# A change to a kernel

A Trainium2 kernel in raw Bass for eight cores. Each change is traced through the code before it is run; then its result is given, and at the end why.

## The inputs

From the reference program:

~~~python
kernel_name = 'mk_prb_d1_jaxref_1024_b3e958'
def setup_inputs(seed: int = 0):
    np.random.seed(seed)
    _w = jnp.asarray
    def _L0_attn_setup():
        import jax, jax.numpy as jnp
        import numpy as np
        EMBED_DIM = 1024
        NUM_HEADS = 16
        HEAD_DIM = EMBED_DIM // NUM_HEADS
        key = jax.random.key(seed)
        k1, k2, k3 = jax.random.split(key, 3)
        B, S, E = (2, 2048, EMBED_DIM)
        x = jax.random.normal(k1, (B, S, E), dtype=jnp.float32)
        w_qkv = jax.random.normal(k2, (3 * E, E), dtype=jnp.float32) * (1.0 / np.sqrt(E))
        w_out = jax.random.normal(k3, (E, E), dtype=jnp.float32) * (1.0 / np.sqrt(E))
        return {'x': x, 'w_qkv': w_qkv, 'w_out': w_out}
    _L0_attn_in = _L0_attn_setup()
    def _L0_ffn_setup():
        import jax, jax.numpy as jnp
        import numpy as np
        B, S, D, H, E, K = (4, 2048, 1024, 4096, 4, 2)
        key = jax.random.key(seed)
        ks = jax.random.split(key, 7)
        s1 = 1.0 / np.sqrt(D)
        s2 = 1.0 / np.sqrt(H)
        return {'x': jax.random.normal(ks[0], (B, S, D), jnp.float32), 'w1': jax.random.uniform(ks[1], (E, D, H), jnp.float32, -s1, s1), 'b1': jax.random.uniform(ks[2], (E, H), jnp.float32, -s1, s1), 'w2': jax.random.uniform(ks[3], (E, H, D), jnp.float32, -s2, s2), 'b2': jax.random.uniform(ks[4], (E, D), jnp.float32, -s2, s2), 'wr': jax.random.uniform(ks[5], (D, E), jnp.float32, -s1, s1), 'br': jax.random.uniform(ks[6], (E,), jnp.float32, -s1, s1)}
    _L0_ffn_in = _L0_ffn_setup()
    _d = {
        "L0_attn_x": _L0_attn_in["x"],
        "L0_attn_w_qkv": _L0_attn_in["w_qkv"],
        "L0_attn_w_out": _L0_attn_in["w_out"],
        "L0_ffn_w1": _L0_ffn_in["w1"],
        "L0_ffn_b1": _L0_ffn_in["b1"],
        "L0_ffn_w2": _L0_ffn_in["w2"],
        "L0_ffn_b2": _L0_ffn_in["b2"],
        "L0_ffn_wr": _L0_ffn_in["wr"],
        "L0_ffn_br": _L0_ffn_in["br"],
    }
    _x0 = _d["L0_attn_x"]
    _d["L0_attn_x"] = jax.random.normal(jax.random.fold_in(jax.random.key(seed), 1), (8, 2048, 1024), dtype=_x0.dtype)
    del _x0
    return _d
~~~

## The kernel

This version passes the check below. Parts that the changes do not touch are left out, as marked.

~~~python
import contextlib
import numpy as np
import concourse.bass as bass
import concourse.mybir as mybir
from concourse.bass_utils import run_bass_kernel_spmd
F32 = mybir.dt.float32
BF16 = mybir.dt.bfloat16
I32 = mybir.dt.int32
AF = mybir.ActivationFunctionType
ALU = mybir.AluOpType
AX = mybir.AxisListType
S = 2048
D = 1024
NE = 4
HID = 4096
NTS = 16
NDC = 8
NPAIR = 8
CAP = 1088
NT = 8
XS = 1152
NQT = 8
STEPS = [(hp, qt, s) for hp in range(NPAIR) for qt in range(NQT) for s in range(qt + 1)]
N_ST = len(STEPS)
PER_PAIR = N_ST // NPAIR
def is_last(i):
    return STEPS[i][2] == STEPS[i][1]
def is_first(i):
    return STEPS[i][2] == 0
def blocks_of(i):
    hp, qt, s = STEPS[i]
    return (2 * s, 256), (2 * s + 1, 128 if s == qt else 256)
def step_cost(i):
    return 0.9 if is_last(i) else 1.0
LAST_N = np.cumsum([is_last(i) for i in range(N_ST)]).tolist()
LOG_PIECES = [(ts, k) for ts in range(NTS) for k in range(NE)]
ROUTE = ("logits", "max", "cmp", "mask", "gate", "gate2", "gate3")
LATE = ("cum", "slot", "slot2", "high", "low", "scr", "B0", "B1", "B2", "B3", "B4",
        "A0a", "A0b", "A1a", "A1b", "A2a", "A2b", "A3a", "A3b")
N_LOG = 3 * len(LOG_PIECES) - 2
STEP_LATE = N_LOG + 11
NP = 6
P_MOVE = (198, 252)
I_GATHER = 234
def tile_groups():
    order = []
    for ts in range(NTS):
        order.append(("v", 0, ts))
        if ts % 4 == 3:
            order += [("k", 0, ts // 4), ("q", 0, ts // 4)]
    n_front = len(order)
    size = {"k": 8, "q": 8, "v": 8, "o": 8, "rank": 1, "list": 16, "x": 4}
    due, free = {}, {}
    for hp in range(1, NPAIR):
        for tt in range(4):
            due[("k", hp, tt)] = PER_PAIR * hp + tt * (2 * tt + 1) + 2 * tt
            due[("q", hp, tt)] = PER_PAIR * hp + tt * (2 * tt + 1)
            free[("k", hp, tt)] = free[("q", hp, tt)] = PER_PAIR * (hp - 1) - 2
    for ts in range(NTS):
        n = ts // 2
        due[("v", 1, ts)] = 4 * PER_PAIR + n * (n + 1) // 2 + n + 4
        free[("v", 1, ts)] = 0
    todo = sorted(due, key=lambda g: (due[g], g[0], g[2]))
    total = 8 * len(todo) + 72
    all_ = sum(step_cost(k) for k in range(N_ST))
    done, at, soon, now = {}, [None, 0], [], [0]
    n_qk, n_a, n_b, n_c = [[0] * (N_ST // 2 + 1) for _ in range(4)]
    def pull(n):
        got, end = 0, False
        while n > 0 and not end:
            if at[0] is None:
                ready = [x for x in todo if free[x] <= now[0]]
                if soon and not (ready and due[ready[0]] <= now[0] + 9):
                    g = soon.pop(0)
                else:
                    if not ready:
                        break
                    g = ready[0]
                    todo.remove(g)
                at[0], at[1] = g, 0
                order.append(g)
            at[1] += 1
            n, got = n - 1, got + 1
            if at[1] == size[at[0][0]]:
                done[at[0]] = now[0]
                at[0] = None
                end = True
        return got, end
    def need(step):
        late = [g for g in todo if due[g] <= step]
        left = size[at[0][0]] - at[1] if at[0] else 0
        return 8 * len(late) + left if late or at[0] and due.get(at[0], 999) <= step else 0
    pops, cum, n_list = 0, 0.0, 0
    for j in range(N_ST // 2 + 1):
        i = 2 * j
        now[0] = i
        while need(i + 3):
            got, _ = pull(1)
            n_qk[j] += got
            pops += got
        cum += sum(step_cost(k) for k in (i, i + 1) if k < N_ST)
        if i == N_LOG + 6:
            soon.append(("rank",))
            pops -= 1
        if i >= STEP_LATE + len(LATE) and n_list < NE:
            soon.append(("list", n_list))
            n_list += 1
            pops -= 16
        for b in range(3):
            if i == I_GATHER + 8 * b + 10:
                soon += [("x", t, half) for t in range(3 * b, 3 * b + 3) for half in range(2)]
                pops -= 24
        for k in (i - 8, i - 7):
            if k >= 7 * PER_PAIR and is_last(k) and STEPS[k][1] % 2 == 1:
                q = STEPS[k][1] // 2
                for ts in range(4 * q, 4 * q + 4):
                    for half in range(2):
                        todo.append(("o", ts, half))
                        due[todo[-1]], free[todo[-1]] = 999, 0
        want = max(0, int(round(total * min(1.0, cum / all_))) - pops, need(i + 7))
        if i >= 2 and is_first(i - 2) and not is_last(i - 2):
            n_a[j], _ = pull(want)
        elif i >= 2 and is_last(i - 2) or soon and soon[0][0] == "x" and at[0] is None:
            n_b[j], _ = pull(want)
        n_c[j], _ = pull(max(want - n_a[j] - n_b[j], 4 if soon and soon[0][0] == "x" else 0))
        pops += n_a[j] + n_b[j] + n_c[j]
    n_loop = len(order)
    todo += [("o", ts, half) for ts in range(NTS) for half in range(2)
             if ("o", ts, half) not in done and ("o", ts, half) not in todo and ("o", ts, half) != at[0]]
    for g in todo:
        free[g] = 0
    while todo or at[0]:
        pull(1)
    return order, size, n_front, n_loop, n_qk, n_a, n_b, n_c, done
ORDER, SIZE, N_FRONT, N_LOOP, N_QK, N_A, N_B, N_C, DONE_AT = tile_groups()
PLACE = {g: n for n, g in enumerate(ORDER)}
def kq_done(hp):
    gs = [(x, hp, tt) for x in "kq" for tt in range(4)]
    return max(DONE_AT.get(g, -2) for g in gs) + 2, max(PLACE[g] for g in gs)
BANK = {g: (0, 1, 5, 6)[n % 4] if n < N_FRONT else 0 if n < N_LOOP else (2, 3, 4, 0)[(n - N_LOOP) % 4]
        for n, g in enumerate(ORDER)}
def on_act(g):
    return g[0] == "v" and g[1] == 0 or g[0] == "o" and g[2] == 1 and PLACE[g] >= N_LOOP
def before_in_bank(n):
    same = [p for p in range(n) if BANK[ORDER[p]] == BANK[ORDER[n]]]
    return same[-1] if same else -1
EV_ACT = np.cumsum([on_act(g) for g in ORDER]).tolist()
EV_DVE = np.cumsum([not on_act(g) for g in ORDER]).tolist()
def finished(start, n):
    out, pos = [], 0
    for g in ORDER[N_FRONT:]:
        pos += SIZE[g[0]]
        if start < pos <= start + n:
            out.append(g)
    return out, start + n
def rows_done(j):
    start = sum(N_QK[:j]) + sum(N_A[:j]) + sum(N_B[:j]) + sum(N_C[:j])
    out, _ = finished(start, N_QK[j] + N_A[j] + N_B[j] + N_C[j])
    return [g[1] for g in out if g[0] == "o" and g[2] == 1]
def build_nc():
    nc = bass.Bass("TRN2", target_bir_lowering=False)
    x_h = nc.dram_tensor("x", [S, D], F32, kind="ExternalInput")
    wqk_h = nc.dram_tensor("wqk", [NPAIR, 128, 2048], F32, kind="ExternalInput")
    wv_h = nc.dram_tensor("wv", [2, 128, 4096], F32, kind="ExternalInput")
    wo_h = nc.dram_tensor("wo", [128, 8192], F32, kind="ExternalInput")
    w1_h = nc.dram_tensor("w1", [NE, D, HID], F32, kind="ExternalInput")
    b1_h = nc.dram_tensor("b1t", [128, 128], F32, kind="ExternalInput")
    w2_h = nc.dram_tensor("w2", [NE, HID, D], F32, kind="ExternalInput")
    b2_h = nc.dram_tensor("b2", [NE, D], F32, kind="ExternalInput")
    wr_h = nc.dram_tensor("wrt", [NE, D], F32, kind="ExternalInput")
    br_h = nc.dram_tensor("br", [NE], F32, kind="ExternalInput")
    y_h = nc.dram_tensor("y", [S, D], F32, kind="ExternalOutput")
    xn_h = nc.dram_tensor("xn_tm", [S, D], BF16, kind="Internal")
    crow_h = nc.dram_tensor("crow", [NE, D], F32, kind="Internal")
    y2 = y_h.ap().rearrange("n (h d) -> (n h) d", h=2)
    base = (nc.sbuf_base + 31) // 32 * 32
    def at(name, shape, dt, off):
        return nc.alloc_sbuf_tensor_at(name, shape, dt, offset=base + off)
    top = [0]
    def small(name, shape, dt=F32):
        size = 2 if dt == BF16 else 4
        for s in shape[1:]:
            size *= s
        t = at(name, shape, dt, top[0])
        top[0] += (size + 31) // 32 * 32
        return t
# ... lines 187 to 227 left out
    high = small("high", [128, 64])
    low = small("low", [128, 64])
# ... lines 230 to 241 left out
    SMALL = 10304
# ... lines 243 to 245 left out
    o_g = o_v + 49152
    o_qk = o_g + 8192
# ... lines 248 to 269 left out
    i128 = at("i128", [128, 128], I32, o_xg + 16384)
    amat = [at(f"amat{e}", [128, 2048], BF16, o_wv + 4096 * e) for e in range(NE)]
    bmat = at("bmat", [128, 5120], BF16, o_xg)
    scr = at("scr", [128, 1024], F32, o_xg + 10240)
    lst = at("lst", [128, 320], F32, o_xg + 14336)
    NXT = 12
    xt = [at(f"xt{t}", [128, 1024], F32, o) for t, o in
          enumerate([o_cat + 4096 * t for t in range(8)] + [o_p + 4096 * t for t in range(4)])]
    xnb = [at(f"xnb{i}", [128, 1024], BF16, (o_g if i < 4 else o_qk) + 2048 * i) for i in range(8)]
    xl = [at(f"xl{i}", [128, 1024], F32, o) for i, o in
          enumerate((o_g, o_g + 4096, o_cat + 24576, o_cat + 28672))]
    xr = [at(f"xr{i}", [128, 1024], F32, o) for i, o in enumerate((o_wp, o_wp + 4096, o_g, o_g + 4096))]
    w1b = [at(f"w1b{i}", [128, 4096], BF16, o_xn + 8192 * i) for i in range(4)]
    h_sb = at("h_sb", [128, 16 * CAP], BF16, o_v)
    b2bc = at("b2bc", [128, 1024], F32, o_v + 34816)
    cbc = at("cbc", [128, 1024], F32, o_v + 34816 + 4096)
    cful = at("cful", [128, 1024], F32, o_v + 34816 + 8192)
    yh = at("yh", [128, 512], F32, o_v + 34816 + 12288)
    cp = at("cp", [128, 512], F32, o_p + 16384)
    w2b = [at(f"w2b{i}", [128, 4096], BF16, o_qk + 8192 * i) for i in range(4)]
    yacc = at("yacc", [128, NT * 1024], F32, o_cat)
    xg = [at("xg0", [128, 8 * XS], BF16, o_xg), at("xg1", [128, 8 * XS], BF16, o_wv)]
    xstA = [at(f"xstA{i}", [128, 1024], BF16, o_g + 2048 * i) for i in range(3)]
    NB = 7
    xstB = [at(f"xstB{i}", [128, 1024], BF16, o_wv + 18432 + 2048 * i if i < 3 else o_g + 2048 * (i - 3))
            for i in range(NB)]
    assert o_xg + 18432 <= nc.sbuf_top - base, (o_xg + 18432, nc.sbuf_top - base)
    SC = [nc.alloc_psum_tensor(f"SC{i}", [128, 1024], F32) for i in range(3)]
    PC = nc.alloc_psum_tensor("PC", [128, 512], F32)
    PF = nc.alloc_psum_tensor("PF", [128, 512], F32)
    ACC = PC
    FB = [PF[:], PC[:], SC[0][:, 0:512], SC[0][:, 512:1024], SC[1][:, 0:512],
          SC[2][:, 0:512], SC[2][:, 512:1024]]
    PH = [SC[2][:, 0:512], SC[2][:, 512:1024], PC[:], PF[:]]
    PY = [SC[0][:], SC[1][:]]
    ctx = contextlib.ExitStack()
    def sem(name):
        return ctx.enter_context(nc.semaphore(name))
    s_con, s_b1, s_br, s_wr = sem("consts"), sem("b1"), sem("br"), sem("wr")
    s_x, s_xl = [sem(f"x{t}") for t in range(NXT)], [sem(f"xl{b}") for b in range(4)]
    s_wva, s_wv, s_wq, s_wo = sem("wv0a"), [sem("wv0"), sem("wv1")], [sem("wq0"), sem("wq1")], sem("wo")
    s_mv, s_r = sem("mean_var"), sem("rstd")
    s_xnb, s_xs, s_tin = sem("xnb_made"), [sem(f"xn_stored{b}") for b in range(8)], sem("xn_transposed")
    s_tea = sem("xn_evicted")
    s_g, s_gev, s_gea = sem("group_done"), sem("group_evicted_dve"), sem("group_evicted_act")
    s_lx = sem("logits_of_tile")
    s_qk, s_exp, s_msk, s_av = sem("scores"), sem("exp"), sem("masked"), sem("values")
    s_nb, s_ln, s_rcp, s_cat = sem("acc_copied"), sem("log_sum"), sem("inv_sum"), sem("cat_made")
    s_dif, s_ex, s_msk2, s_lists = sem("gate_dif"), sem("gate_exp"), sem("mask2_made"), sem("list_operands")
    s_idx, s_hp, s_hps, s_hidx = sem("idx_made"), sem("half_made"), sem("half_shifted"), sem("half_idx_made")
    s_xy, s_y0 = sem("x_in_y"), [sem(f"y0_{b}") for b in range(4)]
    s_ga, s_xz = [sem(f"gathA{t}") for t in range(3)], sem("xg_zeroed")
    s_gb, s_tr, s_xe = [sem(f"gathB{t}") for t in range(NB)], sem("rows_transposed"), sem("rows_evicted")
    s_w1, s_w2 = [sem(f"w1_{b}") for b in range(4)], [sem(f"w2_{b}") for b in range(4)]
    s_b2, s_cp, s_crow, s_cbc = sem("b2_row"), sem("cp_made"), sem("crow_stored"), sem("cbc_read")
    s_cful, s_yhf, s_yf = sem("cful_made"), sem("yh_final"), sem("y_final")
    s_h, s_gelu, s_py, s_pye = sem("h_done"), sem("gelu"), sem("py_done"), sem("py_evicted")
    s_sc, s_sch, s_scc = sem("scat"), sem("scat_half"), sem("scat_const")
    mv3 = mv[:].rearrange("p (t c) -> p t c", c=2)
    def v_pair(half, ts):
        return bass.AP(v_sb, ts * 1536 + half * 768, [[NTS * 1536, 128], [192, 4], [128, 2], [1, 64]])
    def p_of(i):
        if i % NP < 4:
            return p_fix[i % NP]
        return p_mov[sum(i >= m for m in P_MOVE)][i % NP - 4]
    class Stage:
        def __init__(self, slot0, chunks, half):
            self.slot0, self.chunks, self.half = slot0, chunks, half
            self.n = len(chunks)
            self.at = [sum(chunks[:k]) for k in range(self.n)]
            self.py = {}
            for step in range(8):
                for t in (["h"] if half else []) + list(range(NT)):
                    self.py[(step, t)] = len(self.py)
        def tile_q(self, e_, t):
            return e_ * 16 + self.slot0 // 128 + t
    main = Stage(0, (364, 364, 360), True)
    rest = Stage(1024, (512, 512), False)
    MAIN_PY = len(main.py)
# ... lines 349 to 351 left out
    def rows_before(first, e_):
        return 9 * (e_ - 1) if first else 27 + 8 * e_
    def turned(f, e_, u, hc):
        t = {1: 0, 2: 1, 3: 2, 4: 3, 5: 4, 6: 5, 7: 6, 12: 7, 13: 8}.get(hc, 9) if u else 9
        return t if e_ < NE - 1 and t < (9 if f else 8) else None
    def sp_b2(s, e_):
        s.dma_start(b2bc[:], bass.AP(b2_h, e_ * D, [[0, 128], [1, D]])).then_inc(s_b2, 16)
    def sp_crow(s, e_):
        s.wait_ge(s_cp, e_ + 1)
        for k in range(2):
            s.dma_start(bass.AP(crow_h, e_ * D + k * 512, [[512, 1], [1, 512]]),
                        cp[64 * k + 63:64 * k + 64, :]).then_inc(s_crow, 16)
        s.wait_ge(s_crow, 32 * (e_ + 1))
        s.dma_start(cbc[:], bass.AP(crow_h, e_ * D, [[0, 128], [1, D]])).then_inc(s_cbc, 16)
    def sp_ffn(s, st):
        f = st.half
        for e_ in range(NE):
            if f:
                sp_crow(s, e_)
                if e_ < NE - 1:
                    s.wait_ge(s_cful, e_ + 1)
                    sp_b2(s, e_ + 1)
            else:
                if e_ > 0:
                    s.wait_ge(s_pye, PY0[f] + st.py[(2 * e_ - 1, NT - 1)] + 1)
                s.dma_start(cbc[:], bass.AP(crow_h, e_ * D, [[0, 128], [1, D]])).then_inc(s_cbc, 16)
    def sp_prog(s):
        for ts in range(NTS):
# ... lines 380 to 389 left out
        for b in range(8):
            s.wait_ge(s_xs[b], 32)
        for ts in range(NTS):
            if ts >= 4:
                s.wait_ge(s_lx, ts - 3)
            s.dma_start(xl[ts % 4][:], x_h.ap()[ts * 128:(ts + 1) * 128, :]).then_inc(s_xl[ts % 4], 16)
        for ts in range(NTS):
            s.wait_ge(s_av, N_LOG + 2 * ts)
            s.dma_start(y_h.ap()[ts * 128:(ts + 1) * 128, :], x_h.ap()[ts * 128:(ts + 1) * 128, :]).then_inc(s_xy, 16)
        s.wait_ge(s_hp, 1)
# ... lines 400 to 407 left out
    def pool_wqk(g, hp):
        g.dma_start(wp[hp % 2][:], wqk_h.ap()[hp]).then_inc(s_wq[hp % 2], 16)
    def pool_wv(g, i):
        g.dma_start(wv[i][:], wv_h.ap()[i]).then_inc(s_wv[i], 16)
    def pool_w1(g, step, b):
        e_, u = divmod(step, 2)
        g.dma_start(w1b[b][:].rearrange("p (dc hh) -> p dc hh", hh=512),
                    w1_h.ap()[e_, :, u * 2048 + b * 512:u * 2048 + (b + 1) * 512]
                    .rearrange("(dc p) hh -> p dc hh", p=128)).then_inc(s_w1[b], 16)
    def pool_w2(g, step, b):
        e_, u = divmod(step, 2)
        r0 = u * 2048 + b * 512
        g.dma_start(w2b[b][:].rearrange("p (hc d2) -> p hc d2", d2=1024),
                    w2_h.ap()[e_, r0:r0 + 512, :].rearrange("(hc p) d2 -> p hc d2", p=128)).then_inc(s_w2[b], 16)
    def pool_gather(g, q, buf, sem_):
        g.indirect_dma_start(buf[:], None, xn_h.ap(), bass.IndirectOffsetOnAxis(idx_sb[:, q:q + 1], 0)
                             ).then_inc(sem_, 16)
    def pool_expert_rows(g, st, e_, ts):
        for t in ts:
            m = rows_before(st.half, e_) + t
            if m >= NB:
                g.wait_ge(s_tr, m - NB + 1)
            pool_gather(g, st.tile_q(e_, t), xstB[m % NB], s_gb[m % NB])
    def pool_scatter(g, q, src, sem_):
        g.indirect_dma_start(y_h.ap(), bass.IndirectOffsetOnAxis(idx_sb[:, q:q + 1], 0), src, None,
                             compute_op=ALU.add).then_inc(sem_, 16)
    def pool_const(g, e_, t):
        q = e_ * 16 + 8 + t
        if t == 0:
            g.indirect_dma_start(y_h.ap(), bass.IndirectOffsetOnAxis(uidx[:, q:q + 1], 0), cful[0:64, :],
                                 None, compute_op=ALU.add).then_inc(s_scc, 16)
        else:
            pool_scatter(g, q, cful[:], s_scc)
# ... lines 441 to 486 left out
    def pool_cat(g, m):
        hp, q = divmod(m, 4)
        g.wait_ge(s_rcp, m + 1)
        o = hp * S + q * 512
        g.tensor_tensor(cat[0:64, o:o + 512], nb[m % 2][0:64, 0:512], rcp[0:64, :], ALU.mult)
        g.tensor_tensor(cat[64:128, o:o + 512], nb[m % 2][64:128, 512:1024], rcp[64:128, :], ALU.mult).then_inc(s_cat)
        g.wait_ge(s_cat, m + 1)
    def pool_add_y(g, ts):
        for half in range(2):
            gr = ("o", ts, half)
            g.wait_ge(s_gea if on_act(gr) else s_gev, (EV_ACT if on_act(gr) else EV_DVE)[PLACE[gr]])
        g.dma_start(y_h.ap()[ts * 128:(ts + 1) * 128, :], xr[ts % 4][:], accum_op=ALU.add
                    ).then_inc(s_y0[ts % 4], 16)
    def pool_prog(g):
# ... lines 501 to 537 left out
                        pattern=[[1, 4], [-1, 4]], channel_multiplier=0)
        g.affine_select(out=tri_bf[:], in_=tri_bf[:], compare_op=ALU.is_ge, fill=0.0,
                        base=0, pattern=[[1, 128]], channel_multiplier=-1).then_inc(s_con)
        for ts in range(NTS):
            if ts == 12:
                pool_wqk(g, 1)
                pool_wv(g, 1)
            g.wait_ge(s_xnb, ts + 1)
            g.dma_start(xn_h.ap()[ts * 128:(ts + 1) * 128, :], xnb[ts % 8][:]).then_inc(s_xs[ts % 8], 16)
        rows = 0
        for i in range(N_ST):
            for k in (i - 7, i - 8):
                if 0 <= k and is_last(k) and STEPS[k][1] % 2 == 1 and k + (8 if STEPS[k][1] == 1 else 7) == i:
                    pool_cat(g, LAST_N[k] // 2 - 1)
            for hp in range(NPAIR - 2):
                if i == kq_done(hp)[0]:
                    g.wait_ge(s_g, kq_done(hp)[1] + 1)
                    pool_wqk(g, hp + 2)
            if i == I_GATHER:
                g.wait_ge(s_idx, 1)
                g.dma_start(wo[:], wo_h.ap()).then_inc(s_wo, 16)
            if i >= I_GATHER and (i - I_GATHER) % 8 == 0 and rows < 9:
                if rows:
                    g.wait_ge(s_g, PLACE[("x", rows - 1, 1)] + 1)
                for t in range(rows, rows + 3):
                    pool_gather(g, t, xstA[t % 3], s_ga[t % 3])
                rows += 3
                for k in range(3):
                    g.wait_ge(s_ga[k], 16 * (rows // 3))
            if i == kq_done(7)[0]:
                g.wait_ge(s_g, kq_done(7)[1] + 1)
                for b in range(4):
                    pool_w1(g, 0, b)
                g.wait_ge(s_xy, 16 * NTS)
            if i % 2 == 0 and i > kq_done(7)[0]:
                for ts in rows_done(i // 2 - 1):
                    pool_add_y(g, ts)
        for j in (N_ST // 2 - 1, N_ST // 2):
            for ts in rows_done(j):
                pool_add_y(g, ts)
        pool_cat(g, 31)
        added = [ts for j in range(N_ST // 2 + 1) for ts in rows_done(j)]
        for ts in range(len(added), NTS):
            if ts == max(12, len(added)):
                g.wait_ge(s_cat, 32)
                for b in range(4):
                    pool_w2(g, 0, b)
            pool_add_y(g, ts)
        g.wait_ge(s_hidx, 1)
        pool_ffn(g, main)
        with g.If(g.value_load(nmxi[0:1, 0:1]) > CAP - 1):
            pool_ffn(g, rest)
    cursor = [0, 0]
    def pe_group_mm(t, n):
        while n > 0:
            place, dc = cursor
            gr = ORDER[place]
            kind, b = gr[0], BANK[gr]
            if dc == 0:
                prev = before_in_bank(place)
                if prev >= 0:
                    t.wait_ge(s_gea if on_act(ORDER[prev]) else s_gev,
                              (EV_ACT if on_act(ORDER[prev]) else EV_DVE)[prev])
                if kind in "kq":
                    hp, tt = gr[1:]
                    t.wait_ge(s_wq[hp % 2], 16 * (hp // 2 + 1))
                    t.wait_ge(s_tea, 4 * tt + 4)
                if kind == "v":
                    half, ts = gr[1:]
                    t.wait_ge(s_wv[half] if half else s_wva, 16)
                    t.wait_ge(s_tea, ts + 1)
                if kind == "o":
                    t.wait_ge(s_wo, 16)
                    t.wait_ge(s_cat, 28 + gr[1] // 4 + 1)
                if kind == "x":
                    t.wait_ge(s_ga[gr[1] % 3], 16 * (gr[1] // 3 + 1))
                if kind == "rank":
                    t.wait_ge(s_msk2, 1)
                if kind == "list":
                    t.wait_ge(s_lists, gr[1] + 1)
            if kind == "rank":
                t.matmul(FB[0][:, 0:64], tri[:], mask2[:], start=True, stop=True)
                t.matmul(FB[0][:, 64:128], onesq[:], mask2[:], start=True, stop=True).then_inc(s_g)
            elif kind == "x":
                ch = gr[2] * 4 + dc
                m = t.matmul(FB[b][:, dc * 128:(dc + 1) * 128], xstA[gr[1] % 3][:, ch * 128:(ch + 1) * 128],
                             identb[:], start=True, stop=True)
                if dc == 3:
                    m.then_inc(s_g)
            elif kind == "list":
                e_, ts = gr[1], dc
                m = t.matmul(FB[b][:, 0:80], amat[e_][:, ts * 128:(ts + 1) * 128],
                             bmat[:, (ts * 4 + e_) * 80:(ts * 4 + e_ + 1) * 80], start=(ts == 0), stop=(ts == NTS - 1))
                if ts == NTS - 1:
                    m.then_inc(s_g)
            else:
                if kind == "v":
                    half, ts = gr[1:]
                    if (half, ts, dc) == (0, 0, 4):
                        t.wait_ge(s_wv[0], 16)
                    lhs = xn_fm[:, dc * S + ts * 128:dc * S + (ts + 1) * 128]
                    rhs = wv[half][:, dc * 512:(dc + 1) * 512]
                elif kind == "o":
                    ts, half = gr[1:]
                    lhs = cat[:, dc * S + ts * 128:dc * S + (ts + 1) * 128]
                    rhs = wo[:, dc * 1024 + half * 512:dc * 1024 + (half + 1) * 512]
                else:
                    hp, tt = gr[1:]
# ... lines 646 to 649 left out
                if dc == NDC - 1:
                    m.then_inc(s_g)
            cursor[1] += 1
            if cursor[1] == SIZE[kind]:
                cursor[0], cursor[1] = place + 1, 0
            n -= 1
    def pe_xn(t, ts):
        tb = SC[ts % 2]
        t.wait_ge(s_xnb, ts + 1)
        if ts >= 2:
            t.wait_ge(s_tea, ts - 1)
        for dc in range(NDC):
            m = t.matmul(tb[:, dc * 128:(dc + 1) * 128], xnb[ts % 8][:, dc * 128:(dc + 1) * 128],
                         identb[:], start=True, stop=True)
        m.then_inc(s_tin)
    def pe_scores(t, i):
# ... lines 666 to 670 left out
        else:
            for b in (5, 6):
                prev = max(p for p in range(N_FRONT) if BANK[ORDER[p]] == b)
                t.wait_ge(s_gea if on_act(ORDER[prev]) else s_gev,
                          (EV_ACT if on_act(ORDER[prev]) else EV_DVE)[prev])
        if is_first(i) or s % 2 == 0:
            t.wait_ge(s_gev, max(EV_DVE[PLACE[("k", hp, (2 * s + 1) // 4)]], EV_DVE[PLACE[("q", hp, qt // 2)]]))
        for u, (kb, n) in enumerate(blocks_of(i)):
            for h in range(2):
                m = t.matmul(SC[i % 3][:, h * 512 + u * 256:h * 512 + u * 256 + n],
                             k_sb[hp % 2][h * 64:h * 64 + 64, kb * 128:(kb + 1) * 128],
                             q_sb[hp % 2][h * 64:h * 64 + 64, (qt + 1) * 256 - n:(qt + 1) * 256],
                             start=True, stop=True)
        m.then_inc(s_qk)
    def pe_values(t, i):
        hp, qt, s = STEPS[i]
# ... lines 687 to 691 left out
        if on_act(g):
            t.wait_ge(s_gea, EV_ACT[PLACE[g]])
        else:
            t.wait_ge(s_gev, EV_DVE[PLACE[g]])
        if i == 0:
            prev = max(p for p in range(N_FRONT) if BANK[ORDER[p]] == 1)
            t.wait_ge(s_gea if on_act(ORDER[prev]) else s_gev,
                      (EV_ACT if on_act(ORDER[prev]) else EV_DVE)[prev])
        elif is_first(i):
# ... lines 701 to 719 left out
        for dc in range(NDC):
# ... lines 721 to 723 left out
    def pe_ffn(t, st):
# ... lines 725 to 728 left out
        for step in range(8):
            e_, u = divmod(step, 2)
            if u == 0 and f:
                t.wait_ge(s_xz, e_ + 1)
            elif u == 0:
                t.wait_ge(s_xe, rows_before(f, e_) + 8)
            for hc in range(16):
# ... lines 736 to 741 left out
                for k in range(n):
# ... lines 743 to 747 left out
                    elif i == 3:
                        last = max(p for p in range(len(ORDER)) if BANK[ORDER[p]] == 0)
                        t.wait_ge(s_gea if on_act(ORDER[last]) else s_gev,
                                  (EV_ACT if on_act(ORDER[last]) else EV_DVE)[last])
                    elif i == 2:
# ... lines 753 to 791 left out
        for ts in range(NTS):
# ... lines 793 to 820 left out
    def act_v_out(a, ts):
        gr = ("v", 0, ts)
        a.wait_ge(s_g, PLACE[gr] + 1)
        a.activation(v_pair(0, ts), FB[BANK[gr]].rearrange("p (a h c) -> p a h c", h=2, c=64),
                     AF.Identity).then_inc(s_gea)
    def act_o_out(a, gr):
        ts = gr[1]
        a.wait_ge(s_g, PLACE[gr] + 1)
        if ts >= 4:
            a.wait_ge(s_y0[ts % 4], 16 * (ts // 4))
        a.activation(xr[ts % 4][:, 512:1024], FB[BANK[gr]], AF.Identity).then_inc(s_gea)
    def act_xn_out(a, ts):
        a.wait_ge(s_tin, ts + 1)
        a.activation(bass.AP(xn_fm, ts * 128, [[NDC * S, 128], [S, NDC], [1, 128]]),
                     SC[ts % 2][:, 0:1024].rearrange("p (c t) -> p c t", t=128), AF.Identity).then_inc(s_tea)
    def act_rstd(a, ts):
        a.wait_ge(s_mv, ts + 1)
        a.activation(std_a[:, ts:ts + 1], mv3[:, ts:ts + 1, 1], AF.Ln, bias=ceps[:, 0:1])
        a.drain()
        a.activation(r_a[:, ts:ts + 1], std_a[:, ts:ts + 1], AF.Exp, scale=-0.5).then_inc(s_r)
    def act_exp(a, i):
        a.wait_ge(s_qk, i + 1)
        if i >= NP:
            a.wait_ge(s_av, i - NP + 1)
        if i == P_MOVE[0] + 4:
            a.wait_ge(s_lx, NTS)
        n = 384 if is_last(i) else 512
        a.activation(p_of(i)[:].rearrange("p (h c) -> p h c", h=2)[:, :, 0:n],
                     SC[i % 3][:].rearrange("p (h c) -> p h c", h=2)[:, :, 0:n],
                     AF.Exp, bias=cneg8[:, 0:1], scale=0.125).then_inc(s_exp)
    def act_log(a, m, h):
        b = nb[m % 2]
        if h == 0:
            a.wait_ge(s_nb, 2 * m + 2)
            if m >= 1:
                a.wait_ge(s_cat, m)
            a.activation(rcp[0:64, :], b[64:128, 0:512], AF.Ln)
        else:
            a.activation(rcp[64:128, :], b[0:64, 512:1024], AF.Ln).then_inc(s_ln)
    def act_inverse(a, m):
        a.wait_ge(s_ln, m + 1)
        a.activation(rcp[:], rcp[:], AF.Exp, scale=-1.0).then_inc(s_rcp)
    def act_sums(a, i):
        for d in range(4, 8):
            k = i - d
            if 0 <= k < N_ST and is_last(k) and STEPS[k][1] % 2 == 1:
                m = LAST_N[k] // 2 - 1
                at_ = {1: (5, 6, 7), 7: (4, 4, 5)}.get(STEPS[k][1], (4, 5, 6))
                if d == at_[0]:
                    act_log(a, m, 0)
                if d == at_[1]:
                    act_log(a, m, 1)
                if d == at_[2]:
                    act_inverse(a, m)
# ... lines 875 to 887 left out
    def act_prog(a):
# ... lines 889 to 891 left out
                act_rstd(a, m)
            if 1 <= m < NTS + 1:
                act_xn_out(a, m - 1)
            if m >= 3:
                act_v_out(a, m - 3)
        act_exp(a, 0)
        for i in range(N_ST):
            if i + 1 < N_ST:
                act_exp(a, i + 1)
            if i == N_LOG + 2:
                a.wait_ge(s_dif, 1)
                a.activation(exa[:], g2a[:], AF.Exp).then_inc(s_ex)
            act_sums(a, i)
        for i in range(N_ST, N_ST + 7):
            act_sums(a, i)
        for gr in ORDER[N_LOOP:]:
            if on_act(gr):
                act_o_out(a, gr)
        a.wait_ge(s_b1, 16)
# ... lines 911 to 918 left out
    cmpb4 = cmpb[:].rearrange("p (t e j) -> p t e j", e=4, j=4)
    def dve_logit(v, ts, k):
        v.drain()
        if k == 0:
            v.wait_ge(s_xl[ts % 4], 16 * (ts // 4 + 1))
        m = v.scalar_tensor_tensor(junk[:], xl[ts % 4][:], mv[:, 2 * ts:2 * ts + 1], wr_bc[:, k * 1024:(k + 1) * 1024],
                                   ALU.subtract, ALU.mult, accum_out=lraw[:, ts * 4 + k:ts * 4 + k + 1])
        if k == NE - 1:
            m.then_inc(s_lx)
    def dve_route(v, what):
# ... lines 929 to 977 left out
        if what == "slot":
            v.tensor_copy(nef[:], cumA[:, 60:64])
            v.tensor_tensor(cumB[:], cumA[:], totf[:], ALU.subtract)
            v.drain()
            v.tensor_reduce(nmxf[:], nef[:], AX.X, ALU.max)
            v.tensor_tensor(spf[:], spf[:], cumB[:], ALU.add)
            v.drain()
            v.tensor_copy(nmxi[:], nmxf[:])
        if what == "slot2":
            v.tensor_tensor(unf[:].rearrange("p (ts k) -> p ts k", k=4), bass.AP(tid_f, 0, [[16, 128], [1, 16], [0, 4]]),
                            bass.AP(nef, 0, [[4, 128], [0, 16], [1, 4]]), ALU.add)
# ... lines 989 to 991 left out
            v.tensor_tensor(spf[:], spf[:], unf[:], ALU.subtract)
            v.drain()
            v.tensor_tensor(spf[:], spf[:], mask2[:], ALU.mult)
            v.drain()
            v.tensor_tensor(posf[:], spf[:], unf[:], ALU.add)
        scr3 = scr[:].rearrange("p (q k) -> p q k", k=16)
        if what == "high":
            v.tensor_tensor(scr3, bass.AP(posf, 0, [[64, 128], [1, 64], [0, 16]]),
                            bass.AP(thr16, 0, [[16, 128], [0, 64], [1, 16]]), ALU.is_ge)
            v.drain()
            v.tensor_reduce(high[:], scr3, AX.X, ALU.add)
        if what == "low":
            v.scalar_tensor_tensor(low[:], high[:], -128.0, posf[:], ALU.mult, ALU.add)
        if what == "scr":
            v.tensor_tensor(scr3, bass.AP(high, 0, [[64, 128], [1, 64], [0, 16]]),
                            bass.AP(iota16, 0, [[16, 128], [0, 64], [1, 16]]), ALU.is_equal)
        b3 = bmat[:].rearrange("p (q c k) -> p q c k", c=5, k=16)
        if what == "B0":
            v.tensor_scalar_mul(b3[:, :, 0, :], scr3, tid_f[:, 0:1])
        if what == "B1":
            v.tensor_tensor(bass.AP(bmat, 16, [[5120, 128], [320, 16], [80, 4], [1, 16]]),
                            scr[:].rearrange("p (t e k) -> p t e k", e=4, k=16),
                            bass.AP(iota16, 0, [[16, 128], [1, 16], [0, 4], [0, 16]]), ALU.mult)
        if what in ("B2", "B3", "B4"):
            c = int(what[1]) - 2
            g = (g1, g2, g3)[c]
            v.tensor_tensor(b3[:, :, 2 + c, :], scr3, bass.AP(g, 0, [[64, 128], [1, 64], [0, 16]]), ALU.mult)
        if what[0] == "A":
            e_, t0 = int(what[1]), 8 * (what[2] == "b")
            if what == "A0a":
                v.wait_ge(s_av, P_MOVE[0])
            m = v.tensor_tensor(amat[e_][:, t0 * 128:(t0 + 8) * 128].rearrange("p (t j) -> p t j", j=128),
                                bass.AP(low, e_ + 4 * t0, [[64, 128], [4, 8], [0, 128]]),
# ... lines 1025 to 1041 left out
    def dve_half_lists(v):
        g3d = gate_sb[:].rearrange("p (e k) -> p e k", e=NE)
        v.tensor_scalar(not63[:], last63[:], -1.0, 1.0, ALU.mult, ALU.add)
        v.wait_ge(s_hps, 32)
        v.drain()
        v.tensor_scalar(hidx[:], hpf[:, 0:4], 2.0, upper[:, 0:1], ALU.mult, ALU.add).then_inc(s_hidx)
        v.tensor_scalar(hgate[:], hpf[:, 4:8], last63[:, 0:1], not63[:, 0:1], ALU.mult, ALU.add)
        v.tensor_scalar(g3d[:, :, 8], g3d[:, :, 8], from63[:, 0:1], None, ALU.mult)
        v.drain()
        v.tensor_scalar(homg[:], hgate[:], -1.0, 1.0, ALU.mult, ALU.add)
    def dve_group_out(v, gr):
        if on_act(gr):
            return
        v.wait_ge(s_g, PLACE[gr] + 1)
        bank = FB[BANK[gr]]
        if gr[0] in "kq":
            hp, tt = gr[1:]
            dst = (q_sb if gr[0] == "q" else k_sb)[hp % 2]
            v.tensor_copy(dst[:, tt * 512:(tt + 1) * 512], bank).then_inc(s_gev)
        elif gr[0] == "v":
            half, ts = gr[1:]
            v.tensor_copy(v_pair(half, ts), bank.rearrange("p (a h c) -> p a h c", h=2, c=64)).then_inc(s_gev)
        elif gr[0] == "o":
            ts, half = gr[1:]
            if ts >= 4:
                v.wait_ge(s_y0[ts % 4], 16 * (ts // 4))
            v.tensor_copy(xr[ts % 4][:, half * 512:(half + 1) * 512], bank).then_inc(s_gev)
# ... lines 1069 to 1071 left out
        elif gr[0] == "rank":
            v.tensor_copy(spf[:], FB[0][:, 0:64])
            v.tensor_copy(totf[:], FB[0][:, 64:128]).then_inc(s_gev)
        else:
            v.tensor_copy(lst[:, gr[1] * 80:(gr[1] + 1) * 80], bank[:, 0:80]).then_inc(s_gev)
            if PLACE[gr] == max(PLACE[("list", e_)] for e_ in range(NE)):
                dve_lists(v)
    def dve_mask(v, i):
        v.wait_ge(s_exp, i + 1)
        d = p_of(i)[:].rearrange("p (b c) -> p b c", b=4)[:, :, 0:128]
        v.tensor_tensor(d, d, bass.AP(tri_bf, 0, [[128, 128], [0, 4], [1, 128]]), ALU.mult).then_inc(s_msk)
    def dve_acc(v, i):
        n = LAST_N[i] - 1
        m, half = divmod(n, 2)
        if m >= 2:
            v.wait_ge(s_cat, m - 1)
        v.wait_ge(s_av, i + 1)
        v.tensor_copy(bass.AP(nb[m % 2], half * 256, [[1024, 128], [512, 2], [1, 256]]),
                      ACC[:].rearrange("p (h c) -> p h c", h=2)).then_inc(s_nb)
# ... lines 1091 to 1113 left out
    def dve_const(v, e_):
        v.wait_ge(s_cbc, 16 * (e_ + 1))
        v.wait_ge(s_scc, 16 * 8 * e_)
        v.tensor_tensor(cful[:], cbc[:], b2bc[:], ALU.add).then_inc(s_cful)
        for k in range(2):
            m = v.scalar_tensor_tensor(yh[64 * k:64 * k + 64, :], cbc[64 * k:64 * k + 64, 512 * k:512 * k + 512],
                                       homg[64 * k:64 * k + 64, e_:e_ + 1], yh[64 * k:64 * k + 64, :],
                                       ALU.mult, ALU.add)
        m.then_inc(s_yhf)
# ... lines 1123 to 1164 left out
    def dve_zero(v, e_):
        v.drain()
        v.memset(bass.AP(xg[e_ % 2], CAP - 1, [[8 * XS, 128], [XS, 8], [1, 1]]), 0.0).then_inc(s_xz)
    def dve_turned(v, f, e_, tile):
        m = rows_before(f, e_) + tile
        v.wait_ge(s_tr, m + 1)
        v.tensor_copy(bass.AP(xg[e_ % 2], tile * 128, [[8 * XS, 128], [XS, 8], [1, 128]]),
                      PY[m % 2].rearrange("p (c t) -> p c t", t=128)).then_inc(s_xe)
    def dve_item(v, i):
        if i % 3 == 0 and i // 3 < len(LOG_PIECES):
            dve_logit(v, *LOG_PIECES[i // 3])
        if N_LOG <= i < N_LOG + len(ROUTE):
            dve_route(v, ROUTE[i - N_LOG])
        if STEP_LATE <= i < STEP_LATE + len(LATE):
            dve_route(v, LATE[i - STEP_LATE])
    def dve_prog(v):
        front = ORDER[:N_FRONT]
        for m in range(NTS + 1):
            if m < NTS:
                v.wait_ge(s_x[m % NXT], 16 * (m // NXT + 1))
                for h in range(2):
                    v.bn_stats(bst[:, (m % 4) * 12 + h * 6:(m % 4) * 12 + h * 6 + 6],
                               xt[m % NXT][:, h * 512:(h + 1) * 512])
                v.drain()
                v.bn_aggr(mv[:, 2 * m:2 * m + 2],
                          bst[:, (m % 4) * 12:(m % 4) * 12 + 12].rearrange("p (h c) -> p h c", c=6)).then_inc(s_mv)
            if m >= 1:
                ts = m - 1
                v.wait_ge(s_r, ts + 1)
                if ts >= 8:
                    v.wait_ge(s_tin, ts - 7)
                    v.wait_ge(s_xs[ts % 8], 16)
                v.tensor_scalar(xnb[ts % 8][:], xt[ts % NXT][:], mv[:, 2 * ts:2 * ts + 1], r_a[:, ts:ts + 1],
                                ALU.subtract, ALU.mult).then_inc(s_xnb)
# ... lines 1199 to 1213 left out
        for j in range(N_ST // 2 + 1):
            i = 2 * j
            out, pos = finished(pos, N_QK[j] + N_A[j])
            for gr in out:
                dve_group_out(v, gr)
            if j and is_last(i - 2):
                dve_acc(v, i - 2)
            if i < N_ST and is_last(i):
                dve_mask(v, i)
            out, pos = finished(pos, N_B[j])
            for gr in out:
                dve_group_out(v, gr)
            if j and is_last(i - 1):
                dve_acc(v, i - 1)
            out, pos = finished(pos, N_C[j])
            for gr in out:
                dve_group_out(v, gr)
            if i < N_ST and is_last(i + 1):
                dve_mask(v, i + 1)
            if i < N_ST:
                dve_item(v, i)
                dve_item(v, i + 1)
            if i == I_GATHER + 16:
                dve_half_lists(v)
        dve_zero(v, 0)
        out, pos = finished(pos, 10 ** 6)
        for gr in out:
            dve_group_out(v, gr)
        dve_ffn(v, main)
        v.drain()
        with v.If(v.value_load(nmxi[0:1, 0:1]) > CAP - 1):
            v.tensor_scalar(omg[:], gate_sb[:], -1.0, None, ALU.mult)
            v.drain()
            dve_ffn(v, rest)
    with nc.Block() as blk:
# ... lines 1249 to 1252 left out
        blk.scalar(act_prog)
    return nc, ctx
_CACHE = {}
def kernel(L0_attn_x, L0_attn_w_qkv, L0_attn_w_out, L0_ffn_w1, L0_ffn_b1,
# ... lines 1257 to 1282 left out
~~~

## The check

Each version is built for the chip and then run in the instruction-level simulator with its race detector on. The run must end, and the outputs must be finite and agree with the reference within bounds. A version can fail by a data race, a semaphore race, a deadlock, NaN or inf, wrong values, a read of memory that it has not written, or a refusal by the build. The simulator fills memory that was never written with NaN and refuses most reads of bytes that still belong to an earlier tile.

## Change 1, to the kernel above

~~~diff
--- before.py
+++ after.py
@@ -35,13 +35,18 @@
 LAST_N = np.cumsum([is_last(i) for i in range(N_ST)]).tolist()
 LOG_PIECES = [(ts, k) for ts in range(NTS) for k in range(NE)]
 ROUTE = ("logits", "max", "cmp", "mask", "gate", "gate2", "gate3")
-LATE = ("cum", "slot", "slot2", "high", "low", "scr", "B0", "B1", "B2", "B3", "B4",
+LATE = ("cum", "slot", "slot2", "high", "high2", "scr", "B0", "B1", "B2", "B3", "B4",
         "A0a", "A0b", "A1a", "A1b", "A2a", "A2b", "A3a", "A3b")
-N_LOG = 3 * len(LOG_PIECES) - 2
-STEP_LATE = N_LOG + 11
+LOG0 = 6
+def log_piece(i):
+    n, at = divmod(i - LOG0, 5)
+    return 2 * n + at // 2 if i >= LOG0 and at in (0, 2) and 2 * n + at // 2 < len(LOG_PIECES) else None
+N_LOG = LOG0 + 5 * len(LOG_PIECES) // 2 - 2
+STEP_LATE = N_LOG + 2 * len(ROUTE)
 NP = 6
-P_MOVE = (198, 252)
-I_GATHER = 234
+P_MOVE = (174, 252)
+I_GATHER = (230, 254)
+X_TILES = (range(0, 4), range(4, 9))
 def tile_groups():
     order = []
     for ts in range(NTS):
@@ -61,7 +66,7 @@
         due[("v", 1, ts)] = 4 * PER_PAIR + n * (n + 1) // 2 + n + 4
         free[("v", 1, ts)] = 0
     todo = sorted(due, key=lambda g: (due[g], g[0], g[2]))
-    total = 8 * len(todo) + 72
+    total = 8 * len(todo) + 64
     all_ = sum(step_cost(k) for k in range(N_ST))
     done, at, soon, now = {}, [None, 0], [], [0]
     n_qk, n_a, n_b, n_c = [[0] * (N_ST // 2 + 1) for _ in range(4)]
@@ -69,7 +74,7 @@
         got, end = 0, False
         while n > 0 and not end:
             if at[0] is None:
-                ready = [x for x in todo if free[x] <= now[0]]
+                ready = [x for x in todo if free[x] <= now[0] and (now[0] >= 8 or x[0] == "v")]
                 if soon and not (ready and due[ready[0]] <= now[0] + 9):
                     g = soon.pop(0)
                 else:
@@ -99,19 +104,19 @@
             n_qk[j] += got
             pops += got
         cum += sum(step_cost(k) for k in (i, i + 1) if k < N_ST)
-        if i == N_LOG + 6:
+        if i == N_LOG + 10:
             soon.append(("rank",))
             pops -= 1
-        if i >= STEP_LATE + len(LATE) and n_list < NE:
+        if i >= STEP_LATE + 2 * len(LATE) and n_list < NE:
             soon.append(("list", n_list))
             n_list += 1
             pops -= 16
-        for b in range(3):
-            if i == I_GATHER + 8 * b + 10:
-                soon += [("x", t, half) for t in range(3 * b, 3 * b + 3) for half in range(2)]
-                pops -= 24
+        for b in range(2):
+            if i == I_GATHER[b] + 10:
+                soon += [("x", t, half) for t in X_TILES[b] for half in range(2)]
+                pops -= 8 * len(X_TILES[b])
         for k in (i - 8, i - 7):
-            if k >= 7 * PER_PAIR and is_last(k) and STEPS[k][1] % 2 == 1:
+            if k >= 7 * PER_PAIR and is_last(k) and STEPS[k][1] == 1:
                 q = STEPS[k][1] // 2
                 for ts in range(4 * q, 4 * q + 4):
                     for half in range(2):
@@ -289,7 +294,8 @@
     w2b = [at(f"w2b{i}", [128, 4096], BF16, o_qk + 8192 * i) for i in range(4)]
     yacc = at("yacc", [128, NT * 1024], F32, o_cat)
     xg = [at("xg0", [128, 8 * XS], BF16, o_xg), at("xg1", [128, 8 * XS], BF16, o_wv)]
-    xstA = [at(f"xstA{i}", [128, 1024], BF16, o_g + 2048 * i) for i in range(3)]
+    xstA = [at(f"xstA{i}", [128, 1024], BF16, o) for i, o in
+            enumerate([o_g, o_g + 2048, o_g + 4096, o_g + 6144, o_qk + 4096, o_qk + 6144])]
     NB = 7
     xstB = [at(f"xstB{i}", [128, 1024], BF16, o_wv + 18432 + 2048 * i if i < 3 else o_g + 2048 * (i - 3))
             for i in range(NB)]
@@ -318,7 +324,7 @@
     s_dif, s_ex, s_msk2, s_lists = sem("gate_dif"), sem("gate_exp"), sem("mask2_made"), sem("list_operands")
     s_idx, s_hp, s_hps, s_hidx = sem("idx_made"), sem("half_made"), sem("half_shifted"), sem("half_idx_made")
     s_xy, s_y0 = sem("x_in_y"), [sem(f"y0_{b}") for b in range(4)]
-    s_ga, s_xz = [sem(f"gathA{t}") for t in range(3)], sem("xg_zeroed")
+    s_ga, s_xz = [sem(f"gathA{t}") for t in range(9)], sem("xg_zeroed")
     s_gb, s_tr, s_xe = [sem(f"gathB{t}") for t in range(NB)], sem("rows_transposed"), sem("rows_evicted")
     s_w1, s_w2 = [sem(f"w1_{b}") for b in range(4)], [sem(f"w2_{b}") for b in range(4)]
     s_b2, s_cp, s_crow, s_cbc = sem("b2_row"), sem("cp_made"), sem("crow_stored"), sem("cbc_read")
@@ -332,6 +338,8 @@
         if i % NP < 4:
             return p_fix[i % NP]
         return p_mov[sum(i >= m for m in P_MOVE)][i % NP - 4]
+    def x_place(t):
+        return t if t < 6 else t - 6
     class Stage:
         def __init__(self, slot0, chunks, half):
             self.slot0, self.chunks, self.half = slot0, chunks, half
@@ -544,7 +552,6 @@
                 pool_wv(g, 1)
             g.wait_ge(s_xnb, ts + 1)
             g.dma_start(xn_h.ap()[ts * 128:(ts + 1) * 128, :], xnb[ts % 8][:]).then_inc(s_xs[ts % 8], 16)
-        rows = 0
         for i in range(N_ST):
             for k in (i - 7, i - 8):
                 if 0 <= k and is_last(k) and STEPS[k][1] % 2 == 1 and k + (8 if STEPS[k][1] == 1 else 7) == i:
@@ -553,20 +560,21 @@
                 if i == kq_done(hp)[0]:
                     g.wait_ge(s_g, kq_done(hp)[1] + 1)
                     pool_wqk(g, hp + 2)
-            if i == I_GATHER:
+            if i == I_GATHER[0]:
                 g.wait_ge(s_idx, 1)
+            if i == I_GATHER[1]:
+                g.wait_ge(s_qk, 7 * PER_PAIR)
+                g.wait_ge(s_g, PLACE[("x", 3, 1)] + 1)
+            if i in I_GATHER:
+                for t in X_TILES[I_GATHER.index(i)]:
+                    pool_gather(g, t, xstA[x_place(t)], s_ga[t])
+                for t in X_TILES[I_GATHER.index(i)]:
+                    g.wait_ge(s_ga[t], 16)
+            if i == I_GATHER[0]:
                 g.dma_start(wo[:], wo_h.ap()).then_inc(s_wo, 16)
-            if i >= I_GATHER and (i - I_GATHER) % 8 == 0 and rows < 9:
-                if rows:
-                    g.wait_ge(s_g, PLACE[("x", rows - 1, 1)] + 1)
-                for t in range(rows, rows + 3):
-                    pool_gather(g, t, xstA[t % 3], s_ga[t % 3])
-                rows += 3
-                for k in range(3):
-                    g.wait_ge(s_ga[k], 16 * (rows // 3))
             if i == kq_done(7)[0]:
                 g.wait_ge(s_g, kq_done(7)[1] + 1)
-                for b in range(4):
+                for b in range(2):
                     pool_w1(g, 0, b)
                 g.wait_ge(s_xy, 16 * NTS)
             if i % 2 == 0 and i > kq_done(7)[0]:
@@ -578,6 +586,8 @@
         pool_cat(g, 31)
         added = [ts for j in range(N_ST // 2 + 1) for ts in rows_done(j)]
         for ts in range(len(added), NTS):
+            if ts in (8, 10):
+                pool_w1(g, 0, ts // 2 - 2)
             if ts == max(12, len(added)):
                 g.wait_ge(s_cat, 32)
                 for b in range(4):
@@ -610,7 +620,7 @@
                     t.wait_ge(s_wo, 16)
                     t.wait_ge(s_cat, 28 + gr[1] // 4 + 1)
                 if kind == "x":
-                    t.wait_ge(s_ga[gr[1] % 3], 16 * (gr[1] // 3 + 1))
+                    t.wait_ge(s_ga[gr[1]], 16)
                 if kind == "rank":
                     t.wait_ge(s_msk2, 1)
                 if kind == "list":
@@ -620,7 +630,7 @@
                 t.matmul(FB[0][:, 64:128], onesq[:], mask2[:], start=True, stop=True).then_inc(s_g)
             elif kind == "x":
                 ch = gr[2] * 4 + dc
-                m = t.matmul(FB[b][:, dc * 128:(dc + 1) * 128], xstA[gr[1] % 3][:, ch * 128:(ch + 1) * 128],
+                m = t.matmul(FB[b][:, dc * 128:(dc + 1) * 128], xstA[x_place(gr[1])][:, ch * 128:(ch + 1) * 128],
                              identb[:], start=True, stop=True)
                 if dc == 3:
                     m.then_inc(s_g)
@@ -898,7 +908,7 @@
         for i in range(N_ST):
             if i + 1 < N_ST:
                 act_exp(a, i + 1)
-            if i == N_LOG + 2:
+            if i == N_LOG + 6:
                 a.wait_ge(s_dif, 1)
                 a.activation(exa[:], g2a[:], AF.Exp).then_inc(s_ex)
             act_sums(a, i)
@@ -998,9 +1008,9 @@
         if what == "high":
             v.tensor_tensor(scr3, bass.AP(posf, 0, [[64, 128], [1, 64], [0, 16]]),
                             bass.AP(thr16, 0, [[16, 128], [0, 64], [1, 16]]), ALU.is_ge)
-            v.drain()
+        if what == "high2":
             v.tensor_reduce(high[:], scr3, AX.X, ALU.add)
-        if what == "low":
+            v.drain()
             v.scalar_tensor_tensor(low[:], high[:], -128.0, posf[:], ALU.mult, ALU.add)
         if what == "scr":
             v.tensor_tensor(scr3, bass.AP(high, 0, [[64, 128], [1, 64], [0, 16]]),
@@ -1056,6 +1066,9 @@
         bank = FB[BANK[gr]]
         if gr[0] in "kq":
             hp, tt = gr[1:]
+            if gr == next(g for g in ORDER if g[0] in "kq" and g[1] == 1):
+                for b in range(4, 8):
+                    v.wait_ge(s_xs[b], 32)
             dst = (q_sb if gr[0] == "q" else k_sb)[hp % 2]
             v.tensor_copy(dst[:, tt * 512:(tt + 1) * 512], bank).then_inc(s_gev)
         elif gr[0] == "v":
@@ -1171,12 +1184,11 @@
         v.tensor_copy(bass.AP(xg[e_ % 2], tile * 128, [[8 * XS, 128], [XS, 8], [1, 128]]),
                       PY[m % 2].rearrange("p (c t) -> p c t", t=128)).then_inc(s_xe)
     def dve_item(v, i):
-        if i % 3 == 0 and i // 3 < len(LOG_PIECES):
-            dve_logit(v, *LOG_PIECES[i // 3])
-        if N_LOG <= i < N_LOG + len(ROUTE):
-            dve_route(v, ROUTE[i - N_LOG])
-        if STEP_LATE <= i < STEP_LATE + len(LATE):
-            dve_route(v, LATE[i - STEP_LATE])
+        if log_piece(i) is not None:
+            dve_logit(v, *LOG_PIECES[log_piece(i)])
+        n = (i - N_LOG) // 2
+        if i >= N_LOG and i % 2 == 0 and n < len(ROUTE) + len(LATE):
+            dve_route(v, (ROUTE + LATE)[n])
     def dve_prog(v):
         front = ORDER[:N_FRONT]
         for m in range(NTS + 1):
@@ -1233,7 +1245,7 @@
             if i < N_ST:
                 dve_item(v, i)
                 dve_item(v, i + 1)
-            if i == I_GATHER + 16:
+            if i == I_GATHER[1]:
                 dve_half_lists(v)
         dve_zero(v, 0)
         out, pos = finished(pos, 10 ** 6)
~~~

### Trace

1. The hunks, in order.
   - `LATE`: "low" becomes "high2". `log_piece` spaces the logits. `N_LOG` goes from 190 to 6+160-2 = 164, `STEP_LATE` from 201 to 178. `P_MOVE[0]` is 174, `I_GATHER` is (230, 254), and `X_TILES` is new.
   - `tile_groups`: `total` uses +64; only "v" groups start before step 8; "rank" is queued at `N_LOG + 10`, lists from `STEP_LATE + 2 * len(LATE)`; x comes in two batches; in-loop "o" only for qt 1.
   - `xstA` has six places; `s_ga` has nine semaphores; `x_place` is new.
   - Pool: two gather batches with waits on `s_qk` and `s_g`; `wo` after the first batch; `w1b` 2 and 3 load at ts 8 and 10.
   - PE: x waits and operands follow. ACT: the gate exp moves to `N_LOG + 6`.
   - DVE: "high" and "high2" split; a wait on `s_xs[4..7]` before the first hp 1 k/q copy; `dve_item` runs one route piece per even step; `dve_half_lists` at 254.

2. Logits. `log_piece(6)` = 0, `log_piece(8)` = 1, `log_piece(11)` = 2. Piece 63 has n = 31 and at = 2, so i = 163, just before `N_LOG` = 164. All 64 pieces run once. `act_exp` waits `s_lx` >= 16 at step 178, the first use of `p_mov[1]`, and nothing on that path needs step 178. Closed by the `P_MOVE[0] + 4` line.

3. Route positions. ROUTE runs at 164, 166, ..., 176. LATE runs at 178 ("cum"), 180 ("slot"), 182, 184 ("high"), 186 ("high2"), ..., 200 ("A0a"), 214 ("A3b"). `A0a` waits `s_av` >= 174, which covers the last `p_mov[0]` readers, steps 172 and 173. The removed drain inside "high" depends on how `dve_route` opens; that line is left out.

4. Gathers. x 0..3 fill places 0..3. Tiles 4..8 take places 4, 5, 0, 1, 2. Before them Pool waits `PLACE[("x", 3, 1)] + 1`, so the earlier reads of places 0..2 are done. Places 4 and 5 lie at `o_qk` + 4096..8191; the address lines for `q_sb` and `k_sb` are left out. `xnb[4..7]` begins at `o_qk` + 8192, and the hp 1 wait guards those bytes. If +4096 belongs to an even pair, `s_qk >= 252` retires the scores of pair 6, its last user. Each tile has its own semaphore, so 16 is unambiguous.

5. Can Pool block at 254 for ever? x 0..3 enter at 240 and up to two groups finish per iteration, so they are out near 248. `dve_acc` first needs a cat made after Pool's position 254 at m = 29, step 257. No cycle appears.

6. `xr[2]` and `xr[3]` share `o_g` with places 0..3. "o" groups enter at 262, where at most one can be pulled; x batch 2 enters at 264 and `soon` goes first. o(2, 0) therefore follows x(8, 1) on PE, and its copy waits that group's `s_g`. The `w1b` loads at ts 8 and 10 always run, because at most four rows are in `added`.

7. "rank" against its reader. "slot" executes `v.tensor_tensor(cumB[:], cumA[:], totf[:], ALU.subtract)` and adds `spf`. The printed writer of `totf`, and of `spf` before this, is `dve_group_out` for "rank". DVE is in program order, so the question is whether the scheduler places "rank" before item 180.

8. The gate in `pull`: `if soon and not (ready and due[ready[0]] <= now[0] + 9)`. "rank" enters `soon` at 174 and cannot start while any ready group is due by 183. Those groups are k/q of pairs 1..4 (32), v half 1 (16, the last two due 144+28+7+4 = 183), and k and q of pair 5 tt 0 (180) plus q tt 1 (5*36+3 = 183). That is 51 groups, 408 matmuls.

9. The pace at 174. `total` = 8*72+64 = 640 and the full cost is 281.6. Through step 175 the cost is 140.8+31.3 = 172.1, so 391 matmuls. `need(181)` covers only 48 groups, 384, and does not raise this. So 48 groups are finished, q(5, 1) is in progress, and v 14 and v 15 have not started. Pair 6 is not free until 178, so nothing later displaced them.

10. Following iterations.
    - i = 174: step 172 is a first step, so `n_a` pulls about 5 more of q(5, 1).
    - i = 176: step 174 is neither first nor last, so only `n_c` pulls. It ends at the end of q(5, 1), because `pull` stops at a group end, although `need(183)` asks for more.
    - i = 178: `need(181)` is 0. One `n_c` pull: `ready[0]` is v 14, due 183 <= 187, so v 14 is taken.
    - i = 180: `need(183)` forces v 15. Then `n_c` takes k(5, 1), due 185 <= 189.
    - i = 182: the next is q(5, 2), due 190 <= 191.

    "rank" waits until the next due step exceeds now+9, near 190.

11. Is this model too strict? In the passing version, "rank" enters at 196 with pace 648*193.5/281.6 = 445: 55 groups, with k(5, 3), due 207, in progress. It ends at 198; at 200 the next group is due 216 > 209, so "rank" is pulled in iteration 200 and copied before item 201, "cum". The old order works exactly, with no iteration to spare. The new one pulls the routing 26 steps earlier, into the crowded stretch of due groups.

12. So at item 180 `totf` and `spf` have not been copied from PSUM. No printed wait holds "slot", and DVE could not usefully wait on its own later copy. The hidden "cum" lines cannot supply the rank data either, since the matmul has not been issued. If no hidden line writes those bytes earlier, they hold the simulator's NaN fill, which spreads through `cumB` and `spf` to the slot positions; the later "rank" copy also overwrites `spf` after the positions were formed.

13. Weighing. Gathers, buffers and semaphores close on the printed lines. The missed "rank" order follows from the build-time schedule and so holds on every run. It should be met first as NaN on the way through routing; the same event could be reported as a read of unwritten memory, or as wrong values if the bytes were initialised in an omitted line.

Verdict before the run: it produces NaN or inf (chance of passing: 7 in 100).

### Result

The version read memory that it had not written, or went out of bounds.

~~~text
RuntimeError: Attempt to read data for sbuf tensor totf_77 (id: 40) accessed memory that's uninitialized
~~~

## Trying a fix

Steps 7 to 12 found this fault: `totf`, buffer `totf_77` in the message, has no copy from "rank" when LATE reads it, by "slot" at 180 at the latest. The repair must place "rank" after "gate3" (176) and before "cum" (178), ahead of due groups.

~~~diff
--- before.py
+++ after.py
@@ -76,5 +76,5 @@
             if at[0] is None:
                 ready = [x for x in todo if free[x] <= now[0] and (now[0] >= 8 or x[0] == "v")]
-                if soon and not (ready and due[ready[0]] <= now[0] + 9):
+                if soon and (soon[0][0] == "rank" or not (ready and due[ready[0]] <= now[0] + 9)):
                     g = soon.pop(0)
                 else:
@@ -105,5 +105,5 @@
             pops += got
         cum += sum(step_cost(k) for k in (i, i + 1) if k < N_ST)
-        if i == N_LOG + 10:
+        if i == STEP_LATE:
             soon.append(("rank",))
             pops -= 1
~~~

At 176 `need(183)` asks enough to end the current group, so at 178 the `n_c` pull starts with "rank". Its one pop ends there, and DVE copies it before item 178, "cum". At 180 `need(183)` still forces the remaining v groups due 183. The lists then finish near 224, before Pool's 230. The main risk is a hidden second fault in the moved gathers or buffers, which rest partly on left-out address lines; passing remains likelier. Chance of passing: 73 in 100.

The patched version passed the check.

The run confirms that `totf` is written before its first read; the patched version was not run on a chip. The patch cures the order. "must place "rank" after "gate3"" is false: by recount the passing kernel pulls "rank" at 196, before its item 196, "gate3". By recount, the `pull` line alone starts "rank" at 174, and the `STEP_LATE` line gives up that earlier start. No run tested either hunk alone.

## Why change 1 failed

The deciding rule is the code's build-time order: DVE runs its queue as written, and no wait can bring forward its own later copy. Before the change, the next group at 196 was k(5, 3), due 207, past 205, so the due rule let "rank" through ahead of "cum" at 201. The message supplies the refused read. A chip would be harmed: it would route with stale `totf` bytes.

The trace in hindsight. The cause was right, but the form ranked first, "NaN on the way through routing", was not: the read of `totf` was refused. Steps 7 and 8 decided it.

Step 9: "q(5, 1) is in progress" is false; 384 matmuls were pulled by 172, and 174 pulls all 8, since `pops -= 1` makes the target 392. Step 10: "about 5 more" is 8. "It ends at the end of q(5, 1)" is false at 176, which takes v 14; 178 takes v 15, 180 k(5, 1). 182 pulls nothing; q(5, 2) comes at 184. "near 190" is 196. Step 11 is false too: by recount the passing version has pulled 440 matmuls by 194, so k(5, 3) is not "in progress" at 196, and "rank" is pulled at 196, not "in iteration 200", so there were iterations to spare before item 201. Step 12's "NaN fill, which spreads" did not occur.

The failing run settles step 12's doubt about hidden initialisation of `totf`. Steps 3, 4 and 12 rested partly on left-out lines; the patched version passed with the moved gathers and buffers of step 4 in place.

To carry over. When fixed-position work is moved earlier beside a deadline-driven build schedule, recompute where the scheduler places its producer, including the rule that lets due groups go first, and compare that with the first reader's position.
